# A change to a kernel

A Trainium2 kernel in raw Bass. Each change is traced through the code before it is run; then its result is given, and at the end why.

## The inputs

From the reference program:

~~~python
kernel_name = 'mk_hybrid_d1_jaxref_r4_2da719'
~~~

The reference program's inputs, by name, type and shape:

~~~text
L0_attn_a_x: float32 [2, 2048, 256]
L0_attn_a_qkv_w: float32 [768, 256]
L0_attn_a_proj_w: float32 [256, 256]
L0_attn_a_proj_b: float32 [256]
L0_attn_a_slopes: float32 [16]
L0_attn_b_proj_w: float32 [256, 256]
L0_attn_b_proj_b: float32 [256]
L0_attn_b_wq: float32 [16, 16, 16]
L0_attn_b_wk: float32 [16, 16, 16]
L0_ffn_w_router: float32 [256]
L0_ffn_W1: float32 [256, 1024]
L0_ffn_b1: float32 [1024]
L0_ffn_W2: float32 [1024, 256]
L0_ffn_b2: float32 [256]
~~~

## The kernel

This version passes the check below. Parts that the changes do not touch are left out, as marked.

~~~python
import math
from contextlib import ExitStack, contextmanager
import numpy as np
import concourse.bass as bass
from concourse import mybir
F32 = mybir.dt.float32
BF16 = mybir.dt.bfloat16
I32 = mybir.dt.int32
U32 = mybir.dt.uint32
ALU = mybir.AluOpType
ACT = mybir.ActivationFunctionType
AX = mybir.AxisListType
P = 128
BATCH, SEQ, DM = 2, 2048, 256
TOK = BATCH * SEQ
NT = TOK // P
HEADS, HD = 16, 16
DH = DM // P
# ... lines 19 to 21 left out
CHUNK = 512
NCHUNK = TOK // CHUNK
EPS = 1e-5
Q_PARTS = (0, 0, 0, 1, 1, 2)
# ... lines 26 to 29 left out
UNIT_Q = 2048
QC = UNIT_Q // CHUNK
VW = 32
GROUP = 3
P_SLOTS = 4
# ... lines 35 to 40 left out
def transpose_steps(pe, act, src, dst, ident, psum, tiles, src_ready, copied, done):
    steps = [(quad, half) for quad in range(tiles // 4) for half in range(DH)]
    def on_pe():
        for n, (quad, half) in enumerate(steps):
# ... lines 45 to 48 left out
            for j in range(4):
                last = pe.matmul(psum[:, n % 4, P * j:P * (j + 1)],
                                 src[:, 4 * quad + j, P * half:P * (half + 1)], ident[:, :],
                                 is_transpose=True, start=True, stop=True)
            last.then_inc(done, 1)
    def on_act():
        for n, (quad, half) in enumerate(steps):
# ... lines 56 to 60 left out
def semaphores(nc, phase):
    taken = []
    def sem(name):
        taken.append(nc.alloc_semaphore(f"{phase}_{name}"))
        return taken[-1]
    yield sem
    nc.clear_and_free_semaphores(taken)
# ... lines 68 to 106 stand in the diff
        def _(pe):
            on_pe, _, _ = transpose_steps(pe, None, hs, hT, sh.ident, psum, NT, hs_ready, copied, transposed)
# ... lines 109 to 118 stand in the diff
    for part in range(3):
        dst = scratch[8 * rt:8 * rt + 8, HD * part:HD * (part + 1), SEQ * b:SEQ * (b + 1)]
        eng.dma_start(dst, buf[:, part, :]).then_inc(stored, 16)
def load_queries(eng, dst, part_of, loaded):
    for part in range(3):
        at, times = HD * Q_PARTS.index(part), Q_PARTS.count(part)
        rows = part_of(part)
        eng.dma_start(dst[at:at + HD * times, :], rows.unsqueeze(0).to_broadcast([times] + list(rows.shape))).then_inc(loaded, 16)
def load_keys(eng, dst, rows_of, loaded):
    at = 0
    for n in (3, 2, 1):
        eng.dma_start(dst[at:at + HD * n, :], rows_of(n)).then_inc(loaded, 16)
        at += HD * n
HALVES_SWAPPED = [HD * (i // HD) + (i + HD // 2) % HD for i in range(32)]
def project(nc, sh, name, hT, q_dram, k_dram, rotary):
# ... lines 134 to 138 left out
    with ExitStack() as ctx:
        sb = lambda n, s, d: ctx.enter_context(nc.sbuf_tensor(f"{name}_{n}", s, d))
        sem = ctx.enter_context(semaphores(nc, name))
# ... lines 142 to 173 left out
        block = ctx.enter_context(nc.Block())
# ... lines 175 to 209 left out
        def _(pe):
            pe.wait_ge(loaded, 32)
            if not rotary:
                for n in range(2 * NCHUNK):
# ... lines 214 to 216 left out
                    for a in range(DH):
                        last = pe.matmul(proj[:, n % 4, :], wv[:, a, P * rt:P * (rt + 1)],
# ... lines 219 to 336 left out
FAR_AT = [0, 0, 4, 12]
FAR = 24
SHIFT, NEAR_SHIFT, FAR_SHIFT = 16.0, 44.0, 40.0
LEAST, MOST, MOST_BEFORE = 1e-8, 1e30, 1e20
def attention(nc, sh, name, q_dram, k_dram, keys, scale, distance=False):
    NK = keys // P
    TILES = [(kt, qc) for kt in range(NK) for qc in range(QC)]
    SIZES = groups_of(len(TILES))
    G = len(SIZES)
# ... lines 346 to 358 left out
    with ExitStack() as ctx:
        sb = lambda n, s, d: ctx.enter_context(nc.sbuf_tensor(f"{name}_{n}", s, d))
        sem = ctx.enter_context(semaphores(nc, name))
        Q = sb("Q", [rows_q, 2, UNIT_Q], BF16)
        K = sb("K", [rows_q, 2, keys], BF16)
# ... lines 364 to 370 left out
        S = ctx.enter_context(nc.psum_tensor(f"{name}_S", [P, 2, GROUP, CHUNK], F32))
        O = ctx.enter_context(nc.psum_tensor(f"{name}_O", [P, 2, CHUNK], F32))
        loaded = [sem("loaded0"), sem("loaded1")]
        scored, exped, weighed, used = sem("scored"), sem("exped"), sem("weighed"), sem("used")
        v_ready, out_copied, turned, inverted, normed = (
# ... lines 376 to 381 stand in the diff
        FILLS = 4 if distance else 2
        def load(sp, h, u):
            cols = slice(UNIT_Q * u, UNIT_Q * (u + 1))
            k_cols = cols if keys == SEQ else slice(0, keys)
            load_queries(sp, Q[:, u, :], lambda part: q_dram[h, HD * part:HD * (part + 1), cols], loaded[u])
            load_keys(sp, K[:, u, :], lambda n: k_dram[h, 0:HD * n, k_cols], loaded[u])
            if distance:
# ... lines 389 to 391 left out
            def _(sp):
                for u in range(2):
                    load(sp, 0, u)
            if distance:
                @block.scalar
                def _(act):
                    for h in range(HEADS):
                        act.activation(near[:, h, :], sh.near_d[:], ACT.Exp, bias=sh.shift[:, 1:2],
                                       scale=sh.slope8[:, h:h + 1])
                        act.activation(far[:, h, :], sh.far_d[:], ACT.Exp, bias=sh.shift[:, 2:3],
                                       scale=sh.slope8[:, h:h + 1])
            @block.gpsimd
            def _(pool):
                pool.memset(V[:], 0.0).then_inc(filled, 1)
                pool.wait_ge(filled, 1)
                pool.memset(V[:, :, :, HD:HD + 1], 1.0).then_inc(filled, 1)
                if distance:
                    pool.memset(VF[:], 0.0).then_inc(filled, 1)
                    pool.wait_ge(filled, 3)
                    pool.memset(VF[:, :, :, HD + 1:HD + 2], 1.0).then_inc(filled, 1)
                pool.wait_ge(filled, FILLS)
                if not distance:
                    for u in range(2):
                        pool.tensor_copy(V[:, u, :, 0:HD], sh.V[:, 0:NK, 0:HD]).then_inc(v_ready, 1)
            @block.vector
            def _(dve):
                if distance:
                    dve.memset(K[ROWS:rows_q, :, :], 1.0)
                dve.memset(sh.within[:], 1.0).then_inc(guarded, 1)
                dve.memset(inv[:], 0.0).then_inc(used, P_SLOTS)
                dve.memset(sums[:], 0.0).then_inc(normed, CREDIT)
        block = ctx.enter_context(nc.Block())
        out_v = sh.attn[:, :, :].rearrange("p (u j a) (h d) -> p u a j h d", u=2, j=4, d=HD)
        @block.sync
        def _(sp):
            with sp.Fori(0, HEADS - 1) as i:
                h = sp.snap(i + 1)
                frees = [sp.snap(i * G2 + G * (u + 1)) for u in range(2)]
                for u in range(2):
                    sp.wait_ge(scored, frees[u])
                    load(sp, h, u)
        def scores(pe, i, gg, first):
# ... lines 434 to 438 left out
            for n, (kt, qc) in enumerate(tiles_of(g)):
                r = rows_q if before(kt, qc) else ROWS
                last = pe.matmul(S[:, gg % 2, n, :], K[0:r, u, P * kt:P * (kt + 1)],
                                 Q[0:r, u, CHUNK * qc:CHUNK * (qc + 1)], start=True, stop=True)
            last.then_inc(scored, 1)
        def weigh(pe, i, gg):
# ... lines 445 to 448 left out
            pe.wait_ge(exped, i * G2 + gg + 1)
# ... lines 450 to 453 left out
            for n, (kt, qc) in enumerate(tiles_of(g)):
                v = VF[:, u, FAR_AT[qc] + kt, :] if before(kt, qc) else V[:, u, kt, :]
                last = pe.matmul(O[32 * qc:32 * (qc + 1), u, :], v, probs[:, gg % P_SLOTS, n, :],
                                 start=kt == 0, stop=kt == NK - 1, skip_group_check=True)
            last.then_inc(used, 1)
        def turn(pe, i, u):
            pe.wait_ge(out_copied, i * 2 + u + 1)
            for a in range(4):
                last = pe.matmul(O[:, u, P * a:P * (a + 1)], sums[:, u, P * a:P * (a + 1)], sh.ident[:, :],
                                 is_transpose=True, start=True, stop=True, skip_group_check=True)
# ... lines 464 to 470 stand in the diff
                        scores(pe, i, ahead, False)
# ... lines 472 to 485 stand in the diff
                for gg in range(G2):
                    n = SIZES[gg % G]
                    act.wait_ge(scored, i * G2 + gg + 1)
                    act.wait_ge(used, i * G2 + gg + 1)
                    act.activation(probs[:, gg % P_SLOTS, 0:n, :], S[:, gg % 2, 0:n, :], ACT.Exp,
                                   bias=sh.shift[:, 0:1], scale=scale).then_inc(exped, 1)
        @block.vector
        def _(dve):
            def copy_out(i, u):
                dve.wait_ge(used, i * G2 + G * (u + 1) + P_SLOTS)
                dve.tensor_copy(sums[:, u, :], O[:, u, :]).then_inc(out_copied, 1)
            def normalise(i, u):
                dve.wait_ge(turned, i * 2 + u + 1)
                turned_sums = O[:, u, :].rearrange("p (a j w) -> p a j w", a=4, j=4)
                dve.reciprocal(inv[:, u, :, :].rearrange("p a j -> p a j"), turned_sums[:, :, :, HD]).then_inc(inverted, 1)
                dve.wait_ge(inverted, i * 2 + u + 1)
                def within(column, limit, op):
                    dve.scalar_tensor_tensor(out=sh.within[:, :, :], in0=turned_sums[:, :, :, column], scalar=limit,
                                             in1=sh.within[:, :, :], op0=op, op1=ALU.mult).then_inc(guarded, 1)
# ... lines 505 to 509 left out
                if distance:
# ... lines 511 to 513 left out
                for a in range(4):
                    last = dve.tensor_tensor(out_v[:, u, a, :, i, :], turned_sums[:, a, :, 0:HD], inv_b[:, a],
                                             ALU.mult)
                last.then_inc(normed, 1)
# ... lines 518 to 524 stand in the diff
                        if diagonal(kt, qc):
                            dve.wait_ge(exped, i * G2 + gg + 1)
                            a = kt % QC
                            p = probs[:, gg % P_SLOTS, n, P * a:]
# ... lines 529 to 547 stand in the diff
                def values(i, u):
                    src = sh.V[:, NK * u:NK * (u + 1), :].rearrange("p t (h d) -> p t h d", d=HD)
                    pool.tensor_copy(V[:, u, :, 0:HD], src[:, :, i, :])
                    for qc in range(1, QC):
                        at, n = FAR_AT[qc], QC * qc
                        f = far[:, i, at:at + n].unsqueeze(2)
                        pool.tensor_tensor(VF[:, u, at:at + n, 0:HD], src[:, 0:n, i, :],
                                           f.to_broadcast([P, n, HD]), ALU.mult)
                    pool.tensor_copy(VF[:, u, :, HD:HD + 1], far[:, i, :].unsqueeze(2)).then_inc(v_ready, 1)
                for u in range(2):
                    values(0, u)
                with pool.Fori(1, HEADS) as i:
                    for u in range(2):
                        pool.wait_ge(used, (i - 1) * G2 + G * (u + 1) + P_SLOTS)
                        values(i, u)
def guard(nc, sh, name, distance):
    with ExitStack() as ctx:
        sb = lambda n, s, d: ctx.enter_context(nc.sbuf_tensor(f"{name}_{n}", s, d))
# ... lines 566 to 568 left out
        sem = ctx.enter_context(semaphores(nc, name))
        reduced, step = sem("reduced"), sem("step")
        block = ctx.enter_context(nc.Block())
        @block.vector
        def _(dve):
            dve.tensor_reduce(least[:, 0:1], sh.within[:, :, :], AX.XY, ALU.min).then_inc(step, 1)
            dve.wait_ge(step, 1)
            if distance:
                dve.tensor_reduce(least[:, 1:2], sh.slope8[:, :], AX.X, ALU.min).then_inc(step, 1)
                dve.wait_ge(step, 2)
                dve.scalar_tensor_tensor(out=outside[:], in0=least[:, 1:2], scalar=0.0, in1=least[:, 0:1],
                                         op0=ALU.is_ge, op1=ALU.mult).then_inc(step, 1)
                dve.wait_ge(step, 3)
                dve.tensor_scalar(outside[:], outside[:], -1.0, 1.0, ALU.mult, ALU.add).then_inc(step, 1)
            else:
                dve.tensor_scalar(outside[:], least[:, 0:1], -1.0, 1.0, ALU.mult, ALU.add).then_inc(step, 1)
            dve.wait_ge(reduced, 1)
            dve.tensor_copy(sh.flag[:], anywhere[0:1, :]).then_inc(step, 1)
            dve.wait_ge(step, 5 if distance else 3)
        @block.gpsimd
        def _(pool):
            pool.wait_ge(step, 4 if distance else 2)
            pool.partition_all_reduce(anywhere[:, :], outside[:, :], P, bass.bass_isa.ReduceOp.max).then_inc(reduced, 1)
def general_attention(nc, sh, name, q_dram, k_dram, keys, scale, distance):
# ... lines 593 to 595 left out
    with ExitStack() as ctx:
        sb = lambda n, s, d: ctx.enter_context(nc.sbuf_tensor(f"{name}_{n}", s, d))
        Q = sb("Q", [ROWS, P], BF16)
        K = sb("K", [ROWS, keys], BF16)
        L = sb("L", [P, keys], F32)
# ... lines 601 to 605 left out
        S = ctx.enter_context(nc.psum_tensor(f"{name}_S", [P, 4, CHUNK], F32))
        T = ctx.enter_context(nc.psum_tensor(f"{name}_T", [P, 2, CHUNK], F32))
        O = ctx.enter_context(nc.psum_tensor(f"{name}_O", [P, CHUNK], F32))
        sem = ctx.enter_context(semaphores(nc, name))
        loaded, scored, biased, taken, maxed, exped = (
            sem("loaded"), sem("scored"), sem("biased"), sem("taken"), sem("maxed"), sem("exped"))
        turned, copied, weighed, inverted, finished, table = (
            sem("turned"), sem("copied"), sem("weighed"), sem("inverted"), sem("finished"), sem("table"))
        with nc.Block() as block:
            @block.vector
            def _(dve):
                dve.memset(inv[:], 0.0).then_inc(finished, 1)
        block = ctx.enter_context(nc.Block())
        out_v = sh.attn[:, :, :].rearrange("p (u t) (h d) -> p u t h d", u=2, d=HD)
        v_v = sh.V[:, :, :].rearrange("p (u t) (h d) -> p u t h d", u=2, d=HD)
        def rounds(eng, body, before=None):
# ... lines 622 to 632 left out
        def _(sp):
            q_v = q_dram.rearrange("h r (u t n) -> h r u t n", u=2, n=P)
            k_v = k_dram.rearrange("h r (u n) -> h r u n", u=2)
            def load(h, u, qt, n):
                free = sp.snap(n + 1)
                sp.wait_ge(finished, free)
                load_queries(sp, Q, lambda part: q_v[h, HD * part:HD * (part + 1), u, qt, :], loaded)
                load_keys(sp, K, lambda m: k_v[h, 0:HD * m, u, :] if keys == SEQ else k_dram[h, 0:HD * m, :], loaded)
            rounds(sp, load)
        @block.tensor
        def _(pe):
            def round_(h, u, qt, n):
                pe.wait_ge(loaded, n * 96 + 96)
                for half in range(NHALF):
                    if half:
                        pe.wait_ge(taken, n * NHALF + half)
                    for j in range(4):
                        at = UNIT_Q * half + CHUNK * j
                        last = pe.matmul(S[:, j, :], Q[:, :], K[:, at:at + CHUNK], start=True, stop=True)
                    last.then_inc(scored, 1)
                pe.wait_ge(exped, n + 1)
                def weigh(quad):
                    pe.wait_ge(copied, n * NQUAD + quad + 1)
                    for j in range(4):
                        kt = 4 * quad + j
                        v = v_v[:, u, kt, h, :] if keys == SEQ else v_v[:, kt // QT, kt % QT, h, :]
                        last = pe.matmul(O[:, 0:HD], probsT[:, quad % 2, P * j:P * (j + 1)], v,
                                         start=kt == 0, stop=kt == keys // P - 1)
                    last.then_inc(weighed, 1)
                for quad in range(NQUAD):
                    for j in range(4):
                        at = CHUNK * quad + P * j
                        last = pe.matmul(T[:, quad % 2, P * j:P * (j + 1)], L[:, at:at + P], sh.ident[:, :],
                                         is_transpose=True, start=True, stop=True)
# ... lines 667 to 672 left out
        def _(act):
            def round_(h, u, qt, n):
                act.wait_ge(maxed, n + 1)
                act.activation(L[:, :], L[:, :], ACT.Exp, bias=neg_max[:, :], accum_out=total[:, :]).then_inc(exped, 1)
                for quad in range(NQUAD):
                    act.wait_ge(turned, n * NQUAD + quad + 1)
                    if quad >= 2:
                        act.wait_ge(weighed, n * NQUAD + quad - 1)
                    act.activation(probsT[:, quad % 2, :], T[:, quad % 2, :], ACT.Copy).then_inc(copied, 1)
            rounds(act, round_)
        @block.vector
        def _(dve):
# ... lines 685 to 710 left out
            rounds(dve, round_, (lambda: dve.wait_ge(table, 2)) if distance else None)
        if distance:
            @block.gpsimd
            def _(pool):
                flag = pool.value_load(sh.flag[0:1, 0:1], min_val=0, max_val=1)
                with pool.If(flag > 0):
                    pool.iota(ahead[:, :], pattern=[[1, 2 * SEQ]], base=-SEQ, channel_multiplier=-1,
                              allow_small_or_imprecise_dtypes=True).then_inc(table, 1)
                    pool.wait_ge(table, 1)
                    pool.tensor_scalar(ahead[:, :], ahead[:, :], 0.0, None, ALU.min).then_inc(table, 1)
                with pool.Else():
                    pass
def project_out(nc, sh):
    with ExitStack() as ctx:
        sb = lambda n, s, d: ctx.enter_context(nc.sbuf_tensor("po_" + n, s, d))
        sem = ctx.enter_context(semaphores(nc, "po_"))
        w = sb("w", [P, DH, DM], F32)
        bias = sb("bias", [P, DM], F32)
        T = sb("T", [P, DH, TOK], F32)
        psum = ctx.enter_context(nc.psum_tensor("po_ps", [P, 4, CHUNK], F32))
# ... lines 731 to 736 stand in the diff
        def _(sp):
            sp.dma_start(w[:], sh.dram["wo"].rearrange("(a p) n -> p a n", p=P)).then_inc(loaded, 16)
            sp.dma_start(bias[:], sh.dram["bo"].rearrange("(o n) -> o n", o=1).to_broadcast([P, DM])).then_inc(loaded, 16)
        @block.tensor
        def _(pe):
            on_pe, _, steps = transpose_steps(pe, None, sh.attn, T, sh.ident, psum, NT, lambda e, q: None,
                                              copied, transposed)
            on_pe()
            pe.wait_ge(loaded, 32)
            for t in range(NT):
                if t % 4 == 0:
                    pe.wait_ge(copied, 2 * (t // 4 + 1))
                if t >= 4:
                    pe.wait_ge(added, t - 3)
                for a in range(DH):
                    last = pe.matmul(acc[:, t % 4, 0:DM], T[:, a, P * t:P * (t + 1)], w[:, a, :],
                                     start=a == 0, stop=a == DH - 1)
                last.then_inc(done, 1)
        @block.scalar
        def _(act):
            _, on_act, _ = transpose_steps(None, act, sh.attn, T, sh.ident, psum, NT, None, copied, transposed)
            on_act()
        @block.gpsimd
        def _(pool):
            pool.wait_ge(loaded, 32)
            for t in range(NT):
                pool.tensor_tensor(sh.x[:, t, :], sh.x[:, t, :], bias[:], ALU.add).then_inc(biased, 1)
        @block.vector
        def _(dve):
            for t in range(NT):
# ... lines 767 to 784 stand in the diff
    HALF = BT // 2
    NF = FF // P
    BC = KEEP // CHUNK
    CT = CHUNK // P
    TURNS = DH * KT // 4
    with ExitStack() as ctx:
        sb = lambda n, s, d: ctx.enter_context(nc.sbuf_tensor(f"{name}_{n}", s, d))
        pb = lambda n, s: ctx.enter_context(nc.psum_tensor(f"{name}_{n}", s, F32))
        sem = ctx.enter_context(semaphores(nc, name))
        w_router = sb("w_router", [P, DM], F32)
        w1 = sb("w1", [P, DH, FF], F32)
# ... lines 796 to 803 stand in the diff
        hs = sb("hs", [P, NT, DM], F32)
        prod = sb("prod", [P, 2, DM], F32)
        scores = sb("scores", [P, NT], F32)
        gate = sb("gate", [P, NT], F32)
        scoresT = sb("scoresT", [BT, BATCH, P], F32)
        all_scores = sb("all_scores", [P, BATCH, SEQ], F32)
        compared = sb("compared", [P, 2, SEQ], BF16)
        tied = sb("tied", [P, 2, P], F32)
        counts = sb("counts", [P, NT, 3], F32)
        rank = sb("rank", [P, NT], F32)
        out_of = sb("out_of", [P, NT], F32)
        index = sb("index", [P, NT], U32)
        kept = sb("kept", [P, BATCH, KT, DM], F32)
        keptT = sb("keptT", [P, DH, KEEP], F32)
        hidden = sb("hidden", [P, 2, NF, CHUNK], F32)
        gathered = sb("gathered", [P, NT, DM], F32)
# ... lines 820 to 828 stand in the diff
        scattered = [sem(f"scattered{b}") for b in range(BATCH)]
        kept_loaded = [sem(f"kept_loaded{b}") for b in range(BATCH)]
        filled, drained, downed, biased = sem("filled"), sem("drained"), sem("downed"), sem("biased")
        stored = [sem(f"stored{b}") for b in range(BATCH)]
        gather_cleared = sem("gather_cleared")
        gathered_sem = [sem(f"gathered{n}") for n in range(2 * BATCH)]
# ... lines 835 to 840 stand in the diff
            sp.dma_start(w1[:], sh.dram["w1"].rearrange("(a p) n -> p a n", p=P)).then_inc(w1_loaded, 16)
            sp.dma_start(b1[:], sh.dram["b1"]).then_inc(w1_loaded, 16)
            sp.dma_start(w2[:], sh.dram["w2"].rearrange("(f p) n -> p f n", p=P)).then_inc(w2_loaded, 16)
            sp.dma_start(b2[:], sh.dram["b2"].rearrange("(o n) -> o n", o=1).to_broadcast([P, DM])).then_inc(w2_loaded, 16)
            def spread_scores(b):
                flat = sh.dram["scores"][SEQ * b:SEQ * (b + 1)]
                sp.wait_ge(scores_copied, b + 1)
                sp.dma_start(flat.rearrange("(t p) -> t p", p=P), scoresT[:, b, :]).then_inc(written[b], 16)
                sp.wait_ge(written[b], 16)
                sp.dma_start(all_scores[:, b, :], flat.rearrange("(o n) -> o n", o=1).to_broadcast([P, SEQ])).then_inc(spread[b], 16)
            def load_kept(b):
                sp.wait_ge(scattered[b], 16 * BT)
                sp.dma_start(kept[:, b, :, :], sh.dram[f"kept{b}"].rearrange("(s p) n -> p s n", p=P)).then_inc(kept_loaded[b], 16)
            def store_updates(b):
                sp.wait_ge(biased, KT * (b + 1))
                sp.dma_start(sh.dram[f"update{b}"].rearrange("(s p) n -> p s n", p=P), kept[:, b, :, :]).then_inc(stored[b], 16)
# ... lines 857 to 861 left out
            if last_layer:
                out_v = sh.dram["out"].rearrange("(t p) c -> p t c", p=P)
                for g in range(2 * BATCH):
                    tiles = slice(HALF * g, HALF * (g + 1))
                    sp.wait_ge(updated, HALF * (g + 1))
                    sp.dma_start(out_v[:, tiles, :], sh.x[:, tiles, :]).then_inc(out_done, 16)
                sp.wait_ge(out_done, 2 * BATCH * 16)
            for b in range(BATCH):
# ... lines 870 to 892 stand in the diff
                    dve.wait_ge(hs_done, t + 1)
                    if t >= 2:
                        dve.wait_ge(scored, t - 1)
                    dve.tensor_tensor_reduce(out=prod[:, t % 2, :], in0=hs[:, t, :], in1=w_router[:, :],
                                             scale=1.0, scalar=0.0, op0=ALU.mult, op1=ALU.add,
# ... lines 898 to 929 stand in the diff
                dve.tensor_tensor(sh.x[:, tiles, :], sh.x[:, tiles, :], hs[:, tiles, :], ALU.add).then_inc(summed, 1)
            def add_bias(c):
                for n in range(CT * c, CT * (c + 1)):
                    dve.wait_ge(downed, n + 1)
                    dve.tensor_tensor(kept[:, n // KT, n % KT, :], down[:, n % 4, 0:DM], b2[:], ALU.add).then_inc(biased, 1)
            def update(g):
                dve.wait_ge(gathered_sem[g], HALF * 16)
# ... lines 937 to 954 stand in the diff
            sum_batch(0)
            dve.wait_ge(spread[1], 16)
# ... lines 957 to 965 left out
            dve.wait_ge(gated, 1)
            dve.wait_ge(summed, 2)
# ... lines 968 to 982 stand in the diff
                return up[:, n % 4, :]
            def turn_kept(b):
                pe.wait_ge(kept_loaded[b], 16)
                for k in range(TURNS):
                    n = BANKS_B * b + k
                    out = bank(n)
                    a, first = k % DH, 4 * (k // DH)
                    for j in range(4):
                        last = pe.matmul(out[:, P * j:P * (j + 1)], kept[:, b, first + j, P * a:P * (a + 1)],
                                         sh.ident[:, :], is_transpose=True, start=True, stop=True)
                    last.then_inc(filled, 1)
                pe.wait_ge(drained, BANKS_B * b + TURNS)
            def up_chunk(c):
                b, at = c // BC, CHUNK * (c % BC)
                for f in range(NF):
                    out = bank(BANKS_B * b + TURNS + NF * (c % BC) + f)
                    for a in range(DH):
                        last = pe.matmul(out, w1[:, a, P * f:P * (f + 1)], keptT[:, a, at:at + CHUNK],
                                         start=a == 0, stop=a == DH - 1)
                    last.then_inc(filled, 1)
            def down_chunk(c):
                b = c // BC
                pe.wait_ge(drained, BANKS_B * b + TURNS + NF * (c % BC + 1))
                for n in range(CT * c, CT * (c + 1)):
                    if n >= 4:
                        pe.wait_ge(biased, n - 3)
                    for f in range(NF):
                        last = pe.matmul(down[:, n % 4, 0:DM], hidden[:, c % 2, f, P * (n % CT):P * (n % CT + 1)],
                                         w2[:, f, :], start=f == 0, stop=f == NF - 1)
                    last.then_inc(downed, 1)
            pe.wait_ge(w1_loaded, 32)
            pe.wait_ge(w2_loaded, 32)
            pe.wait_ge(scores_copied, BATCH)
            for b in range(BATCH):
                turn_kept(b)
                for c in range(BC * b, BC * (b + 1)):
                    up_chunk(c)
                for c in range(BC * b, BC * (b + 1)):
# ... lines 1021 to 1030 stand in the diff
                    n = BANKS_B * b + k
                    a, first = k % DH, 4 * (k // DH)
                    act.wait_ge(filled, n + 1)
                    act.activation(keptT[:, a, P * first:P * (first + 4)], up[:, n % 4, :], ACT.Copy).then_inc(drained, 1)
# ... lines 1035 to 1041 left out
                                       bias=b1[:, f:f + 1]).then_inc(drained, 1)
                if b == 0:
                    act.wait_ge(scored, NT)
# ... lines 1045 to 1050 stand in the diff
                    pool.wait_ge(indexed, g + 1)
                    for t in range(HALF * g, HALF * (g + 1)):
                        pool.indirect_dma_start(
                            out=sh.dram[f"kept{b}"], out_offset=bass.IndirectOffsetOnAxis(index[:, t:t + 1], 0),
                            in_=hs[:, t, :], in_offset=None, bounds_check=KEEP - 1,
                            oob_is_err=False).then_inc(scattered[b], 16)
            pool.wait_ge(gather_cleared, 1)
            for b in range(BATCH):
                pool.wait_ge(stored[b], 16)
                for g in range(2 * b, 2 * b + 2):
                    for t in range(HALF * g, HALF * (g + 1)):
                        pool.indirect_dma_start(
                            out=gathered[:, t, :], out_offset=None, in_=sh.dram[f"update{b}"],
                            in_offset=bass.IndirectOffsetOnAxis(index[:, t:t + 1], 0), bounds_check=KEEP - 1,
# ... lines 1065 to 1070 stand in the diff
    with ExitStack() as ctx:
        sb = lambda n, s, d: ctx.enter_context(nc.sbuf_tensor(n, s, d))
        sh.x = sb("x", [P, NT, DM], F32)
        sh.ident = sb("ident_sb", [P, P], F32)
# ... lines 1075 to 1094 stand in the diff
                    sh.near_d = actx.enter_context(nc.sbuf_tensor("near_d", [P, CHUNK], F32))
                    sh.far_d = actx.enter_context(nc.sbuf_tensor("far_d", [P, FAR], F32))
                sh.V = actx.enter_context(nc.sbuf_tensor(f"V{layer}", [P, NT, DM], F32))
                with nc.sbuf_tensor(f"hT{layer}", [P, DH, TOK], F32) as hT:
                    with nc.sbuf_tensor(f"h{layer}", [P, NT, DM], F32) as h:
                        layer_norm(nc, sh, f"ln{layer}", h, hT)
                    project_scope(nc, sh, layer, hT)
                sh.attn = actx.enter_context(nc.sbuf_tensor(f"attn{layer}", [P, NT, DM], F32))
# ... lines 1103 to 1120 left out
def lay_out(v):
# ... lines 1122 to 1144 left out
    for r, name in enumerate(("wq", "wk")):
        for h in range(HEADS):
            at = HD * (h % 8)
# ... lines 1148 to 1160 left out
    dram = {n: nc.dram_tensor("in_" + n, list(arrays[n].shape), mybir.dt.from_np(arrays[n].dtype),
                              kind="ExternalInput").ap() for n in INPUTS}
    dram["out"] = nc.dram_tensor("out_0", [TOK, DM], F32, kind="ExternalOutput").ap()
    for n, (shape, dt) in SCRATCH.items():
        dram[n] = nc.dram_tensor("scratch_" + n, shape, dt).ap()
# ... lines 1166 to 1174 left out
~~~

## The check

Each version is built for the chip and then run in the instruction-level simulator with its race detector on. The run must end, and the outputs must be finite and agree with the reference within bounds. A version can fail by a data race, a semaphore race, a deadlock, NaN or inf, wrong values, a read of memory that it has not written, or a refusal by the build. The simulator fills memory that was never written with NaN and refuses most reads of bytes that still belong to an earlier tile.

## Change 1, to the kernel above

~~~diff
--- before.py
+++ after.py
@@ -68,39 +68,32 @@
     nc.all_engine_barrier()
 class Shared:
     pass
+def statistics(dve, sh, tiles, stats_done):
+    for t in tiles:
+        dve.bn_stats(sh.stats[:, t, :], sh.x[:, t, :]).then_inc(stats_done, 1)
+    dve.wait_ge(stats_done, tiles.stop)
+    for t in tiles:
+        dve.bn_aggr(sh.mv[:, t, :], sh.stats[:, t, :])
 def layer_norm(nc, sh, name, hs, hT):
-    GT = 8
     with ExitStack() as ctx:
         sb = lambda n, s, d: ctx.enter_context(nc.sbuf_tensor(f"{name}_{n}", s, d))
         sem = ctx.enter_context(semaphores(nc, name))
-        stats = sb("stats", [P, NT, 6], F32)
-        mv = sb("mv", [P, NT, 2], F32)
         var = sb("var", [P, NT], F32)
         std = sb("std", [P, NT], F32)
         rstd = sb("rstd", [P, NT], F32)
         psum = ctx.enter_context(nc.psum_tensor(f"{name}_ps", [P, 4, CHUNK], F32))
-        stats_done, mv_done, var_done, std_done = sem("stats"), sem("mv"), sem("var"), sem("std")
+        var_done, std_done = sem("var"), sem("std")
         rstd_done, hs_done, copied, transposed = sem("rstd"), sem("hs"), sem("copied"), sem("tr")
         block = ctx.enter_context(nc.Block())
         @block.vector
         def _(dve):
-            for g in range(NT // GT):
-                span = slice(GT * g, GT * (g + 1))
-                for t in range(GT * g, GT * (g + 1)):
-                    dve.bn_stats(stats[:, t, :], sh.x[:, t, :]).then_inc(stats_done, 1)
-                dve.wait_ge(stats_done, GT * (g + 1))
-                for t in range(GT * g, GT * (g + 1)):
-                    dve.bn_aggr(mv[:, t, :], stats[:, t, :]).then_inc(mv_done, 1)
-                dve.wait_ge(mv_done, GT * (g + 1))
-                dve.tensor_scalar(var[:, span], mv[:, span, 1], EPS, None, ALU.add).then_inc(var_done, 1)
-            for g in range(NT // GT):
-                span = slice(GT * g, GT * (g + 1))
-                dve.wait_ge(std_done, g + 1)
-                dve.reciprocal(rstd[:, span], std[:, span]).then_inc(rstd_done, 1)
-                dve.wait_ge(rstd_done, g + 1)
-                for t in range(GT * g, GT * (g + 1)):
-                    dve.tensor_scalar(hs[:, t, :], sh.x[:, t, :], mv[:, t, 0:1], rstd[:, t:t + 1],
-                                      ALU.subtract, ALU.mult).then_inc(hs_done, 1)
+            dve.tensor_scalar(var[:], sh.mv[:, :, 1], EPS, None, ALU.add).then_inc(var_done, 1)
+            dve.wait_ge(std_done, 1)
+            dve.reciprocal(rstd[:], std[:]).then_inc(rstd_done, 1)
+            dve.wait_ge(rstd_done, 1)
+            for t in range(NT):
+                dve.tensor_scalar(hs[:, t, :], sh.x[:, t, :], sh.mv[:, t, 0:1], rstd[:, t:t + 1],
+                                  ALU.subtract, ALU.mult).then_inc(hs_done, 1)
         def hs_ready(pe, quad):
             pe.wait_ge(hs_done, 4 * (quad + 1))
         @block.tensor
@@ -109,10 +102,8 @@
             on_pe()
         @block.scalar
         def _(act):
-            for g in range(NT // GT):
-                span = slice(GT * g, GT * (g + 1))
-                act.wait_ge(var_done, g + 1)
-                act.activation(std[:, span], var[:, span], ACT.Sqrt).then_inc(std_done, 1)
+            act.wait_ge(var_done, 1)
+            act.activation(std[:], var[:], ACT.Sqrt).then_inc(std_done, 1)
             _, on_act, _ = transpose_steps(None, act, hs, hT, sh.ident, psum, NT, hs_ready, copied, transposed)
             on_act()
 def store_parts(eng, scratch, rt, b, buf, stored):
@@ -376,6 +367,7 @@
             sem("v_ready"), sem("out_copied"), sem("turned"), sem("inverted"), sem("normed"))
         filled, v_copied = sem("filled"), sem("v_copied")
         guarded = sem("guarded")
+        TURN_AT, COPY_AT = 6, 1
         LOADS = 16 * (7 if distance else 6)
         GUARDS = 3 if distance else 2
         CREDIT = 2
@@ -464,7 +456,7 @@
             last.then_inc(turned, 1)
         @block.tensor
         def _(pe):
-            def head(i, last):
+            def head(i, first, last):
                 for gg in range(G2):
                     ahead = gg + LEAD
                     if ahead < G2:
@@ -472,14 +464,17 @@
                     elif not last:
                         scores(pe, i + 1, ahead - G2, False)
                     weigh(pe, i, gg)
-                    if gg == G + 6:
+                    if gg == TURN_AT and not first:
+                        turn(pe, i - 1, 1)
+                    if gg == G + TURN_AT:
                         turn(pe, i, 0)
-                turn(pe, i, 1)
             for gg in range(LEAD):
                 scores(pe, 0, gg, True)
-            with pe.Fori(0, HEADS - 1) as i:
-                head(i, False)
-            head(HEADS - 1, True)
+            head(0, True, False)
+            with pe.Fori(1, HEADS - 1) as i:
+                head(i, False, False)
+            head(HEADS - 1, False, True)
+            turn(pe, HEADS - 1, 1)
         @block.scalar
         def _(act):
             with act.Fori(0, HEADS) as i:
@@ -518,7 +513,7 @@
             def next_values(i, u):
                 src = sh.V[:, :, :].rearrange("p t (h d) -> p t h d", d=HD)
                 dve.tensor_scalar(V[:, u, :, 0:HD], src[:, :, i + 1, :], 1.0, None, ALU.mult).then_inc(v_ready, 1)
-            def head(i, last):
+            def head(i, first, last):
                 for gg in range(G2):
                     u, g = gg // G, gg % G
                     for n, (kt, qc) in enumerate(tiles_of(g)):
@@ -529,19 +524,24 @@
                             dve.scalar_tensor_tensor(out=p, in0=p, scalar=math.exp(-NEAR_SHIFT),
                                                      in1=near[:, i, 0:CHUNK - P * a], op0=ALU.mult,
                                                      op1=ALU.mult).then_inc(weighed, 1)
-                    if gg == G:
+                    if gg == COPY_AT and not first:
+                        copy_out(i - 1, 1)
+                        if not distance:
+                            next_values(i - 1, 1)
+                    if gg == TURN_AT + 1 and not first:
+                        normalise(i - 1, 1)
+                    if gg == G + COPY_AT:
                         copy_out(i, 0)
                         if not distance and not last:
                             next_values(i, 0)
-                    if gg == G + 7:
+                    if gg == G + TURN_AT + 1:
                         normalise(i, 0)
-                copy_out(i, 1)
-                if not distance and not last:
-                    next_values(i, 1)
-                normalise(i, 1)
-            with dve.Fori(0, HEADS - 1) as i:
-                head(i, False)
-            head(HEADS - 1, True)
+            head(0, True, False)
+            with dve.Fori(1, HEADS - 1) as i:
+                head(i, False, False)
+            head(HEADS - 1, False, True)
+            copy_out(HEADS - 1, 1)
+            normalise(HEADS - 1, 1)
         if distance:
             @block.gpsimd
             def _(pool):
@@ -731,6 +731,7 @@
         acc = ctx.enter_context(nc.psum_tensor("po_acc", [P, 4, CHUNK], F32))
         loaded, copied, transposed, done, added, biased = (
             sem("loaded"), sem("copied"), sem("transposed"), sem("done"), sem("added"), sem("biased"))
+        stats_done = sem("stats_done")
         block = ctx.enter_context(nc.Block())
         on_pe, on_act, steps = None, None, None
         @block.sync
@@ -767,18 +768,23 @@
                 dve.wait_ge(done, t + 1)
                 dve.wait_ge(biased, t + 1)
                 dve.tensor_tensor(sh.x[:, t, :], sh.x[:, t, :], acc[:, t % 4, 0:DM], ALU.add).then_inc(added, 1)
+                if t % 4 == 3:
+                    dve.wait_ge(added, t + 1)
+                    statistics(dve, sh, range(t - 3, t + 1), stats_done)
 def add_attention(nc, sh):
     with semaphores(nc, "aa") as sem:
-        added = sem("added")
+        added, stats_done = sem("added"), sem("stats_done")
+        half = NT // 2
         with nc.Block() as block:
             @block.vector
             def _(dve):
-                half = NT // 2
                 for n in range(2):
                     tiles = slice(half * n, half * (n + 1))
                     dve.tensor_tensor(sh.x[:, tiles, :], sh.x[:, tiles, :], sh.attn[:, tiles, :],
                                       ALU.add).then_inc(added, 1)
-                dve.wait_ge(added, 2)
+                for n in range(2):
+                    dve.wait_ge(added, n + 1)
+                    statistics(dve, sh, range(half * n, half * (n + 1)), stats_done)
 def feed_forward(nc, sh, name, last_layer):
     BT = NT // BATCH
     KT = KEEP // P
@@ -796,8 +802,6 @@
         w2 = sb("w2", [P, NF, DM], F32)
         b1 = sb("b1", [P, NF], F32)
         b2 = sb("b2", [P, DM], F32)
-        stats = sb("stats", [P, NT, 6], F32)
-        mv = sb("mv", [P, NT, 2], F32)
         var = sb("var", [P, NT], F32)
         std = sb("std", [P, NT], F32)
         rstd = sb("rstd", [P, NT], F32)
@@ -820,9 +824,10 @@
         up = pb("up", [P, 4, CHUNK])
         down = pb("down", [P, 4, CHUNK])
         router_loaded, w1_loaded, w2_loaded = sem("router_loaded"), sem("w1_loaded"), sem("w2_loaded")
-        stats_done, mv_done, var_done, std_done = sem("stats_done"), sem("mv_done"), sem("var_done"), sem("std_done")
+        stats_done, var_done, std_done = sem("stats_done"), sem("var_done"), sem("std_done")
         rstd_done, hs_done, scored = sem("rstd_done"), sem("hs_done"), sem("scored")
         turned, scores_copied, counts_cleared = sem("turned"), sem("scores_copied"), sem("counts_cleared")
+        passed = sem("passed")
         written = [sem(f"written{b}") for b in range(BATCH)]
         spread = [sem(f"spread{b}") for b in range(BATCH)]
         counted, ranked, indexed = sem("counted"), sem("ranked"), sem("indexed")
@@ -835,6 +840,9 @@
         gated, summed, updated, out_done = sem("gated"), sem("summed"), sem("updated"), sem("out_done")
         block = ctx.enter_context(nc.Block())
         BANKS_B = TURNS + BC * NF
+        COUNTED = [2 * t + max(t - BT - 1, 0) for t in range(NT + 1)]
+        RANKED = [0, 3, 6, 8, 10]
+        BEHIND = DM + P
         @block.sync
         def _(sp):
             sp.dma_start(w_router[:], sh.dram["wr"].rearrange("(o n) -> o n", o=1).to_broadcast([P, DM])).then_inc(router_loaded, 16)
@@ -870,23 +878,9 @@
                 sp.wait_ge(stored[b], 16)
         @block.vector
         def _(dve):
-            def statistics(b):
-                tiles = range(BT * b, BT * (b + 1))
-                for t in tiles:
-                    dve.bn_stats(stats[:, t, :], sh.x[:, t, :]).then_inc(stats_done, 1)
-                dve.wait_ge(stats_done, BT * (b + 1))
-                for t in tiles:
-                    dve.bn_aggr(mv[:, t, :], stats[:, t, :]).then_inc(mv_done, 1)
-                dve.wait_ge(mv_done, BT * (b + 1))
-                span = slice(BT * b, BT * (b + 1))
-                dve.tensor_scalar(var[:, span], mv[:, span, 1], EPS, None, ALU.add).then_inc(var_done, 1)
             def normalise(b):
-                span = slice(BT * b, BT * (b + 1))
-                dve.wait_ge(std_done, b + 1)
-                dve.reciprocal(rstd[:, span], std[:, span]).then_inc(rstd_done, 1)
-                dve.wait_ge(rstd_done, b + 1)
                 for t in range(BT * b, BT * (b + 1)):
-                    dve.tensor_scalar(hs[:, t, :], sh.x[:, t, :], mv[:, t, 0:1], rstd[:, t:t + 1],
+                    dve.tensor_scalar(hs[:, t, :], sh.x[:, t, :], sh.mv[:, t, 0:1], rstd[:, t:t + 1],
                                       ALU.subtract, ALU.mult).then_inc(hs_done, 1)
             def score(b):
                 for t in range(BT * b, BT * (b + 1)):
@@ -898,32 +892,41 @@
                                              accum_out=scores[:, t:t + 1]).then_inc(scored, 1)
             def copy_scores(b):
                 dve.wait_ge(turned, b + 1)
-                dve.tensor_copy(scoresT[:, b, :], down[0:BT, b, 0:P]).then_inc(scores_copied, 1)
+                dve.tensor_copy(scoresT[:, b, :], down[0:BT, b, DM:DM + P]).then_inc(scores_copied, 1)
+            def higher(t, at):
+                b = t // BT
+                dve.tensor_scalar(compared[:, t % 2, at:SEQ], all_scores[:, b, at:SEQ], scores[:, t:t + 1], None,
+                                  ALU.is_gt, ALU.add, accum_out=counts[:, t, 1:2]).then_inc(counted, 1)
+            def ties(t, at):
+                dve.scalar_tensor_tensor(out=tied[:, t % 2, :], in0=all_scores[:, t // BT, at:at + P],
+                                         scalar=scores[:, t:t + 1], in1=sh.earlier[:], op0=ALU.is_equal,
+                                         op1=ALU.mult, accum_out=counts[:, t, 2:3]).then_inc(counted, 1)
             def count(t):
                 b, at = t // BT, P * (t % BT)
-                own, mine = all_scores[:, b, :], scores[:, t:t + 1]
                 if t >= 2:
-                    dve.wait_ge(counted, 3 * (t - 1))
-                if at:
-                    dve.tensor_scalar(compared[:, t % 2, 0:at], own[:, 0:at], mine, None, ALU.is_ge, ALU.add,
-                                      accum_out=counts[:, t, 0:1]).then_inc(counted, 1)
-                else:
-                    dve.memset(compared[:, t % 2, 0:1], 0.0).then_inc(counted, 1)
-                    dve.wait_ge(counted, 3 * t + 1)
-                dve.tensor_scalar(compared[:, t % 2, at:SEQ], own[:, at:SEQ], mine, None, ALU.is_gt, ALU.add,
-                                  accum_out=counts[:, t, 1:2]).then_inc(counted, 1)
-                dve.scalar_tensor_tensor(out=tied[:, t % 2, :], in0=own[:, at:at + P], scalar=mine,
-                                         in1=sh.earlier[:], op0=ALU.is_equal, op1=ALU.mult,
-                                         accum_out=counts[:, t, 2:3]).then_inc(counted, 1)
+                    dve.wait_ge(counted, COUNTED[t - 1])
+                    if b == 0:
+                        dve.wait_ge(passed, t - 1)
+                if b and at:
+                    dve.tensor_scalar(compared[:, t % 2, 0:at], all_scores[:, b, 0:at], scores[:, t:t + 1], None,
+                                      ALU.is_ge, ALU.add, accum_out=counts[:, t, 0:1]).then_inc(counted, 1)
+                higher(t, at)
+                ties(t, at)
             def rank_half(g):
                 tiles = slice(HALF * g, HALF * (g + 1))
                 for t in range(HALF * g, HALF * (g + 1)):
                     count(t)
-                dve.wait_ge(counted, 3 * HALF * (g + 1))
+                dve.wait_ge(counted, COUNTED[HALF * (g + 1)])
                 dve.tensor_reduce(rank[:, tiles], counts[:, tiles, :], AX.X, ALU.add).then_inc(ranked, 1)
-                dve.wait_ge(ranked, 2 * g + 1)
+                if g < 2:
+                    first = max(HALF * g, 1)
+                    dve.wait_ge(ranked, RANKED[g] + 1)
+                    dve.wait_ge(passed, min(HALF * (g + 1) - 1, BT - 1))
+                    dve.tensor_tensor(rank[:, first:tiles.stop], rank[:, first:tiles.stop],
+                                      down[:, 2 * g, BEHIND + first:BEHIND + tiles.stop], ALU.subtract).then_inc(ranked, 1)
+                dve.wait_ge(ranked, RANKED[g + 1] - 1)
                 dve.tensor_scalar(out_of[:, tiles], rank[:, tiles], float(KEEP), float(16 * SLOTS), ALU.is_ge, ALU.mult).then_inc(ranked, 1)
-                dve.wait_ge(ranked, 2 * g + 2)
+                dve.wait_ge(ranked, RANKED[g + 1])
                 dve.tensor_tensor(index[:, tiles], rank[:, tiles], out_of[:, tiles], ALU.add).then_inc(indexed, 1)
             def sum_batch(b):
                 tiles = slice(BT * b, BT * (b + 1))
@@ -937,18 +940,19 @@
                 for t in range(HALF * g, HALF * (g + 1)):
                     dve.scalar_tensor_tensor(out=sh.x[:, t, :], in0=gathered[:, t, :], scalar=gate[:, t:t + 1],
                                              in1=sh.x[:, t, :], op0=ALU.mult, op1=ALU.add).then_inc(updated, 1)
-            dve.memset(counts[:], 0.0).then_inc(counts_cleared, 1)
-            statistics(0)
+            dve.tensor_scalar(var[:], sh.mv[:, :, 1], EPS, None, ALU.add).then_inc(var_done, 1)
+            dve.wait_ge(std_done, 1)
+            dve.reciprocal(rstd[:], std[:]).then_inc(rstd_done, 1)
+            dve.wait_ge(rstd_done, 1)
             normalise(0)
             dve.wait_ge(router_loaded, 16)
             score(0)
             copy_scores(0)
-            statistics(1)
-            dve.wait_ge(counts_cleared, 1)
+            normalise(1)
+            dve.wait_ge(counts_cleared, 1 + BT)
             dve.wait_ge(spread[0], 16)
             rank_half(0)
             rank_half(1)
-            normalise(1)
             score(1)
             copy_scores(1)
             dve.wait_ge(hs_done, NT)
@@ -968,15 +972,34 @@
             update(0)
             update(1)
             add_bias(3)
-            update(2)
-            update(3)
+            if not last_layer:
+                dve.wait_ge(updated, BT)
+                statistics(dve, sh, range(0, BT), stats_done)
+            for g in (2, 3):
+                update(g)
+                if not last_layer:
+                    dve.wait_ge(updated, HALF * (g + 1))
+                    statistics(dve, sh, range(HALF * g, HALF * (g + 1)), stats_done)
             dve.wait_ge(updated, NT)
         @block.tensor
         def _(pe):
-            for b in range(BATCH):
+            def turn_scores(b):
                 pe.wait_ge(scored, BT * (b + 1))
-                pe.matmul(down[0:BT, b, 0:P], scores[:, BT * b:BT * (b + 1)], sh.ident[:, :], is_transpose=True,
-                          start=True, stop=True).then_inc(turned, 1)
+                pe.matmul(down[0:BT, b, DM:DM + P], scores[:, BT * b:BT * (b + 1)], sh.ident[:, :],
+                          is_transpose=True, start=True, stop=True).then_inc(turned, 1)
+            turn_scores(0)
+            for t in range(BT - 1):
+                pe.wait_ge(counted, COUNTED[t + 1] - 1)
+                if t == 0:
+                    for bank_of_half in (0, 2):
+                        pe.matmul(down[:, bank_of_half, BEHIND:BEHIND + BT], compared[:, 0, 0:P], sh.zeros[:, :],
+                                  start=True, stop=False, skip_group_check=True)
+                for later in range(t + 1, BT):
+                    last = pe.matmul(down[:, later // HALF * 2, BEHIND + later:BEHIND + later + 1],
+                                     compared[:, t % 2, P * later:P * (later + 1)], sh.ones[:, :],
+                                     start=False, stop=t == later - 1, skip_group_check=True)
+                last.then_inc(passed, 1)
+            turn_scores(1)
             def bank(n):
                 if n >= 4:
                     pe.wait_ge(drained, n - 3)
@@ -1021,10 +1044,8 @@
                     down_chunk(c)
         @block.scalar
         def _(act):
-            for b in range(BATCH):
-                span = slice(BT * b, BT * (b + 1))
-                act.wait_ge(var_done, b + 1)
-                act.activation(std[:, span], var[:, span], ACT.Sqrt).then_inc(std_done, 1)
+            act.wait_ge(var_done, 1)
+            act.activation(std[:], var[:], ACT.Sqrt).then_inc(std_done, 1)
             act.wait_ge(w1_loaded, 32)
             for b in range(BATCH):
                 for k in range(TURNS):
@@ -1045,6 +1066,10 @@
                     act.activation(gate[:], scores[:], ACT.Sigmoid).then_inc(gated, 1)
         @block.gpsimd
         def _(pool):
+            pool.memset(counts[:], 0.0).then_inc(counts_cleared, 1)
+            pool.wait_ge(counts_cleared, 1)
+            for t in range(BT):
+                pool.memset(counts[:, t, 0:1], float(P * t)).then_inc(counts_cleared, 1)
             pool.memset(gathered[:], 0.0).then_inc(gather_cleared, 1)
             for b in range(BATCH):
                 for g in range(2 * b, 2 * b + 2):
@@ -1065,6 +1090,31 @@
                             oob_is_err=False).then_inc(gathered_sem[g], 16)
 INPUTS = ["x", "wqk", "wv", "cos", "sin", "slopes", "near_d", "far_d", "back", "wo", "bo",
           "wb", "bb", "bb_col", "wqk_heads", "wr", "w1", "b1", "w2", "b2", "ident", "earlier"]
+def load_tokens(nc, sh):
+    PARTS = 4
+    with semaphores(nc, "load") as sem:
+        part_loaded = [sem(f"part_loaded{n}") for n in range(PARTS)]
+        constants_loaded, stats_done = sem("constants_loaded"), sem("stats_done")
+        tiles = [range(NT // PARTS * n, NT // PARTS * (n + 1)) for n in range(PARTS)]
+        with nc.Block() as block:
+            @block.sync
+            def _(sp):
+                x_v = sh.dram["x"].rearrange("(t p) c -> p t c", p=P)
+                for n in range(PARTS):
+                    span = slice(tiles[n].start, tiles[n].stop)
+                    sp.dma_start(sh.x[:, span, :], x_v[:, span, :]).then_inc(part_loaded[n], 16)
+                sp.dma_start(sh.ident[:], sh.dram["ident"]).then_inc(constants_loaded, 16)
+                sp.dma_start(sh.earlier[:], sh.dram["earlier"]).then_inc(constants_loaded, 16)
+                sp.wait_ge(constants_loaded, 32)
+            @block.vector
+            def _(dve):
+                for n, value in enumerate((-SHIFT, NEAR_SHIFT, FAR_SHIFT)):
+                    dve.memset(sh.shift[:, n:n + 1], value)
+                dve.memset(sh.ones[:], 1.0)
+                dve.memset(sh.zeros[:], 0.0)
+                for n in range(PARTS):
+                    dve.wait_ge(part_loaded[n], 16)
+                    statistics(dve, sh, tiles[n], stats_done)
 def build(nc, dram, stop_after=99):
     sh = Shared()
     sh.dram = dram
@@ -1075,20 +1125,13 @@
         sh.earlier = sb("earlier_sb", [P, P], F32)
         sh.slope8 = sb("slope8", [P, HEADS], F32)
         sh.shift = sb("shift", [P, 3], F32)
+        sh.stats = sb("stats", [P, NT, 6], F32)
+        sh.mv = sb("mv", [P, NT, 2], F32)
+        sh.ones = sb("ones", [P, 1], BF16)
+        sh.zeros = sb("zeros", [P, NT // BATCH], BF16)
         sh.within = sb("within", [P, 4, 4], F32)
         sh.flag = sb("flag", [1, 1], I32)
-        x_loaded = ctx.enter_context(nc.semaphore("x_loaded"))
-        with nc.Block() as block:
-            @block.sync
-            def _(sp):
-                sp.dma_start(sh.x[:], dram["x"].rearrange("(t p) c -> p t c", p=P)).then_inc(x_loaded, 16)
-                sp.dma_start(sh.ident[:], dram["ident"]).then_inc(x_loaded, 16)
-                sp.dma_start(sh.earlier[:], dram["earlier"]).then_inc(x_loaded, 16)
-                sp.wait_ge(x_loaded, 48)
-            @block.vector
-            def _(dve):
-                for n, value in enumerate((-SHIFT, NEAR_SHIFT, FAR_SHIFT)):
-                    dve.memset(sh.shift[:, n:n + 1], value)
+        load_tokens(nc, sh)
         for layer in range(2):
             with ExitStack() as actx:
                 if layer == 0:
~~~

### Trace

1. Hunks, in order.
 - `statistics` is new: `bn_stats` into `sh.stats`, a wait, `bn_aggr` into `sh.mv`. `layer_norm` loses its own statistics and uses one `var`/`std`/`rstd` pass over 32 tiles.
 - Attention: `TURN_AT, COPY_AT = 6, 1`. The u=1 turn, copy, `next_values` and normalise of head i-1 move into head i. Head 0 and head 15 are peeled, with a tail.
 - `project_out` and `add_attention` call `statistics`.
 - `feed_forward`: statistics removed, transposed scores at `down` columns 256..383, `COUNTED`, `RANKED`, `BEHIND = 384`, `passed`, PE counting matmuls, `counts` filled on the Pool engine, end statistics when not the last layer.
 - `load_tokens` and `build`: four loads of x, shared `stats`, `mv`, `ones`, `zeros`.

2. Statistics counts. `dve.wait_ge(stats_done, tiles.stop)` needs a cumulative count equal to the stop. `load_tokens` gives 8, 16, 24, 32. `project_out` gives 4, 8, ..., 32, each after `dve.wait_ge(added, t + 1)`. `add_attention` gives 16, 32, after `added` 1 and 2. `feed_forward` gives 16, 24, 32, after `updated` 16, 24, 32. All match.

3. Does `bn_aggr`, which has no increment, leave `sh.mv` unordered for its reader? The reader `dve.tensor_scalar(var[:], sh.mv[:, :, 1], ...)` stands in a later Block. The writer's phase ends with its Block and `nc.all_engine_barrier()` in `semaphores`. The same boundary covers `sh.shift`, `sh.ones` and `sh.zeros`. Within `feed_forward`, rewriting `sh.mv` follows `dve.wait_ge(hs_done, NT)` and the `std_done` wait, so its old readers are finished.

4. Loading. Each x part has its own semaphore waited at 16, and `constants_loaded` is waited only at its full 32. No partial DMA count is used.

5. Attention, head 1. The DVE at gg=1 calls `copy_out(0, 1)`, waiting `used` at 0 + 2G + 4, which is all of head 0's weighs plus the credit of 4. None of them follows a turn that needs this copy. PE at gg=6 calls `turn(0, 1)`, waiting `out_copied` 2; the copies (0,0) and (0,1) give 2. DVE at gg=7 calls `normalise(0, 1)`, waiting `turned` 2. Its diagonal work for gg≤7 precedes it, so PE's weighs through gg=6 are not starved. ACT needs `used` i*G2+8 for gg=7, which is weighs through gg=3.

6. Head 15: the u=1 work of head 14 comes at gg=1, 6, 7, its own u=0 work at G+1, G+6, G+7, and the tail runs `copy_out(15, 1)`, `turn(15, 1)`, `normalise(15, 1)`. Counts reach 32 in the old order. `next_values(14, 1)` runs in the last head and `next_values(15, ...)` never does, giving 2 + 30 values of `v_ready`. With i=0 no i-1 is formed.

7. Could PE write O bank 1 while DVE reads it? The deferred copy and normalise finish by gg=7, and u=1 weighs start at gg=G; with 64 tiles in groups of 3, G is about 22. Bank 0 is weighed meanwhile, which is a different bank. The waits on `normed` and `v_ready` inside `weigh` are left out. `CREDIT = 2` fits one credit per u, under which head i, u=0 needs only (i-1, 0). A wait on (i-1, 1) there would deadlock, but nothing printed shows one.

8. `counts`. Pool memsets all (1), waits, then 16 memsets of column 0 with 128t, giving 17; DVE waits `1 + BT` = 17. `COUNTED`: entries 1, 16, 17, 18, 32 are 2, 32, 34, 37, 79. The run gives two per tile through t=16, three per tile from 17: 34 + 45 = 79. Agreed.

9. PE counting. At t=0 PE waits `counted` 1, reached by `higher(0, 0)`, which writes all 2048 columns of `compared` slot 0. The `start=True` matmuls against `sh.zeros` set columns 384..399 in banks 0 and 2 to zero. Then `later` 1..15 add with `start=False`. The Trainium skill (PSUM page) says such a matmul accumulates where the bit is set; the zero matmul set those bits, and no later start touches banks 0 or 2 before the reads, since `turn_scores(1)` writes bank 1. At t=7 PE waits 15 and writes only `later` 8..15, bank 2. At t=14 it waits 29 and writes column 399; `passed` becomes 15.

10. Can `compared` be overwritten early? `count(2)` waits `counted` 2 and `passed` 1, so PE has read slot 0. `count(15)` waits `passed` 14. `count(16)` has no `passed` wait of its own, but `rank_half(1)` waited for 15 before it.

11. Is there a bank collision on the read? The PSUM page says two engines on one bank and quadrant collide even at different columns. `rank_half(0)` waits `passed` min(7, 15) = 7, that is, t=0..6 done; every remaining PE write goes to bank 2 while it reads bank 0. `rank_half(1)` waits 15 and reads bank 2, then idle. `copy_scores(0)` on bank 0 precedes the zero matmul through `scores_copied`, `spread[0]` and `counted`. The down chunks follow `scored` 32, issued after both reads. The split over banks 0 and 2 is what keeps this apart.

12. Values. For token j in a later tile the column sums s_j > s_i over i in an earlier tile. So 128t minus it is the number with s_i ≥ s_j, which is the removed `is_ge` count. Tile 0 is left at zero and `first = 1` skips it. Ones and comparisons are exact in BF16, sums in fp32. `tensor_tensor` has one PSUM input, which is legal.

13. `ranked`: g=0 gives 1, 2, 3 with waits 1, 2, 3; g=1 gives 4, 5, 6; g=2 gives 7, 8; g=3 gives 9, 10. They match `RANKED`.

14. Group flags: the last matmul into bank 0 is t=6, `later`=7 with `stop` true; bank 2 ends at t=14, `later`=15 likewise. Columns that never stop are neither read nor rewritten. Space: `stats` and `mv` add 1024 bytes to phases without them, plus about 34 bytes, while `feed_forward` and `layer_norm` drop equal copies. The growth is small.

15. No fault was found. The riskiest new access is the DVE read of `down` bank 0 during PE counting, closed by `dve.wait_ge(passed, min(HALF * (g + 1) - 1, BT - 1))` with the bank split. The remaining doubt lies in the unseen waits of `weigh`. The forecast is a pass.

Verdict before the run: it passes the check (chance of passing: 84 in 100).

### Result

The version passed the check.

## Why change 1 passed

A near version failed with a data race:

~~~text
RaceCondition: Single-core race (core 0)
WRITE(scratch_kept0) without proper synchronization with prior op WRITE(scratch_kept0) that updates ff0_scattered0 to 16, but this WRITE only waited on ff0_scattered0 >= 0. Both are SDMA packets (numbered per (queue, engine) ring, over the whole run, in the order their producers registered them): prior is packet #0 on SWDGE queue 0 (qPoolDynamic) engine 4; current is packet #2 on SWDGE queue 0 (qPoolDynamic) engine 0: different SDMA engines of one queue, and nothing but a waited semaphore orders packets across engines. Remedy: wait the earlier DMA's semaphore before issuing the later one, or k [cut]
[cut]
~~~

From that version to this one:

~~~diff
--- before.py
+++ after.py
@@ -991,8 +991,12 @@
             for t in range(BT - 1):
                 pe.wait_ge(counted, COUNTED[t + 1] - 1)
+                if t == 0:
+                    for bank_of_half in (0, 2):
+                        pe.matmul(down[:, bank_of_half, BEHIND:BEHIND + BT], compared[:, 0, 0:P], sh.zeros[:, :],
+                                  start=True, stop=False, skip_group_check=True)
                 for later in range(t + 1, BT):
                     last = pe.matmul(down[:, later // HALF * 2, BEHIND + later:BEHIND + later + 1],
                                      compared[:, t % 2, P * later:P * (later + 1)], sh.ones[:, :],
-                                     start=t == 0, stop=t == later - 1, skip_group_check=True)
+                                     start=False, stop=t == later - 1, skip_group_check=True)
                 last.then_inc(passed, 1)
             turn_scores(1)
@@ -1108,4 +1112,5 @@
                     dve.memset(sh.shift[:, n:n + 1], value)
                 dve.memset(sh.ones[:], 1.0)
+                dve.memset(sh.zeros[:], 0.0)
                 for n in range(PARTS):
                     dve.wait_ge(part_loaded[n], 16)
@@ -1124,4 +1129,5 @@
         sh.mv = sb("mv", [P, NT, 2], F32)
         sh.ones = sb("ones", [P, 1], BF16)
+        sh.zeros = sb("zeros", [P, NT // BATCH], BF16)
         sh.within = sb("within", [P, 4, 4], F32)
         sh.flag = sb("flag", [1, 1], I32)
~~~

The riskiest place is the PE count of earlier tiles in `down` banks 0 and 2. Columns of one bank are separate sums, but the Trainium skill (PSUM page) says a matmul with the first flag clears the written bits of the whole 2 KiB bank in the quadrants it writes. A later matmul without the flag then overwrites where the bit is clear.

Here one `start=True` matmul per bank against `sh.zeros` writes zero to columns 384 to 399 and sets their bits. Every counting matmul has `start=False`, so each one adds.

The near version used `start=t == 0` for each `later`. At t=0 each start cleared the bits of the columns before it, leaving only column 7 set in bank 0 and column 15 in bank 2. At t=1 the columns of tiles 2 to 6 and 8 to 14 were overwritten and lost tile 0's count.

`rank` subtracts that count, so those ranks came out too large. Two tokens could then likely share an `index`, and two of the unordered `indirect_dma_start` scatters could write one row of `kept0`. The message names two such writes of `scratch_kept0`, ordered only by `ff0_scattered0 >= 0`, but no tokens. The same unordered scatters stand in the passing version; correct, distinct ranks protect them.

On a chip. No chip run of this version is shown, and a pass in the simulator leaves that open.

The trace in hindsight. Step 9 decided it: the zero matmul sets the bits and no later start touches banks 0 or 2 before the reads. Step 11 rightly closed the bank conflict with the `passed` wait and the bank split.

Step 7 is false in "with 64 tiles in groups of 3, G is about 22" as a general count. That fits the call with 2048 keys. Without `distance`, `next_values` copies all 32 tiles of `sh.V` into `V`, so there are 32 × 4 = 128 tiles, about 43 groups. The conclusion is unchanged.

Step 7 also left the `normed` and `v_ready` waits in `weigh` open, as left-out lines. The pass settles that the build and simulator met no deadlock or race there.

To carry over. When several column sums are open at once in one PSUM bank and quadrant, check that only the first matmul there has `start=True` and that it covers or precedes every column, or that the columns were memset to 0 and no matmul there has it. Where the sums become scatter indices, a lost partial sum may be reported as a race between the scatters.
